# A change to a kernel

A Trainium2 kernel in raw Bass. Each change is traced through the code before it is run; then its result is given, and at the end why.

## The inputs

From the reference program:

~~~python
kernel_name = 'mk_seq_postln_d1_jaxref_r4_5e6651'
_drawn_inputs = setup_inputs
def setup_inputs(seed: int=0):
    np.random.seed(seed)
    _w = jnp.asarray
    def _L0_attn_setup():
        import math
        import jax, jax.numpy as jnp
        import numpy as np
        B, S, DIM, HEADS = (1, 512, 256, 16)
        HEAD_DIM = DIM // HEADS
        key = jax.random.key(seed)
        ks = jax.random.split(key, 6)
        scale = DIM ** (-0.5)
        x = jax.random.normal(ks[0], (B, S, DIM), jnp.float32)
        wq = jax.random.normal(ks[1], (DIM, DIM), jnp.float32) * scale
        wk = jax.random.normal(ks[2], (DIM, DIM), jnp.float32) * scale
        wv = jax.random.normal(ks[3], (DIM, DIM), jnp.float32) * scale
        wo = jax.random.normal(ks[4], (DIM, DIM), jnp.float32) * scale
        pope_bias = -jax.random.uniform(ks[5], (HEADS, HEAD_DIM), jnp.float32) * 3.0
        return {'x': x, 'wq': wq, 'wk': wk, 'wv': wv, 'wo': wo, 'pope_bias': pope_bias}
    _L0_attn_in = _L0_attn_setup()
    def _L0_ffn_setup():
        import math
        import jax, jax.numpy as jnp
        import numpy as np
        D_MODEL = 256
        D_HIDDEN = 1024
        N_EXPERTS = 8
        TOP_K = 2
        CAPACITY_FACTOR = 1.25
        key = jax.random.key(seed)
        ks = jax.random.split(key, 8)
        s = 0.02
        x = jax.random.normal(ks[0], (4, 512, D_MODEL), dtype=jnp.float32)
        router_w = jax.random.normal(ks[1], (D_MODEL, N_EXPERTS), dtype=jnp.float32) * s
        router_b = jnp.zeros((N_EXPERTS,), dtype=jnp.float32)
        w1 = jax.random.normal(ks[2], (N_EXPERTS, D_MODEL, D_HIDDEN), dtype=jnp.float32) * s
        b1 = jnp.zeros((N_EXPERTS, D_HIDDEN), dtype=jnp.float32)
        w2 = jax.random.normal(ks[3], (N_EXPERTS, D_HIDDEN, D_MODEL), dtype=jnp.float32) * s
        b2 = jnp.zeros((N_EXPERTS, D_MODEL), dtype=jnp.float32)
        return {'x': x, 'router_w': router_w, 'router_b': router_b, 'w1': w1, 'b1': b1, 'w2': w2, 'b2': b2}
    _L0_ffn_in = _L0_ffn_setup()
    _d = {'L0_attn_x': _L0_attn_in['x'], 'L0_attn_wq': _L0_attn_in['wq'], 'L0_attn_wk': _L0_attn_in['wk'], 'L0_attn_wv': _L0_attn_in['wv'], 'L0_attn_wo': _L0_attn_in['wo'], 'L0_attn_pope_bias': _L0_attn_in['pope_bias'], 'L0_ffn_router_w': _L0_ffn_in['router_w'], 'L0_ffn_router_b': _L0_ffn_in['router_b'], 'L0_ffn_w1': _L0_ffn_in['w1'], 'L0_ffn_b1': _L0_ffn_in['b1'], 'L0_ffn_w2': _L0_ffn_in['w2'], 'L0_ffn_b2': _L0_ffn_in['b2']}
    _x0 = _d['L0_attn_x']
    _d['L0_attn_x'] = jax.random.normal(jax.random.fold_in(jax.random.key(seed), 1), (4, 1024, 256), dtype=_x0.dtype)
    del _x0
    return _d
def setup_inputs(seed=0):
    import zlib
    import numpy as np
    out = dict(_drawn_inputs(seed))
    spreads = {'L0_ffn_router_b': (0.0, 0.473), 'L0_ffn_b1': (0.0, 0.8), 'L0_ffn_b2': (0.0, 0.4)}
    factors = {}
    for name, (base, spread) in spreads.items():
        noise = np.random.default_rng([zlib.crc32(name.encode()), seed]).standard_normal(out[name].shape)
        drawn = base * np.exp(spread * noise) if base else spread * noise
        out[name] = jnp.asarray(drawn.astype(out[name].dtype))
    for name, factor in factors.items():
        out[name] = (out[name] * factor).astype(out[name].dtype)
    return out
~~~

## The kernel

This version passes the check below. Parts that the changes do not touch are left out, as marked.

~~~python
from contextlib import ExitStack
import concourse.bass as bass
from concourse import mybir
F32 = mybir.dt.float32
F32R = mybir.dt.float32r
BF16 = mybir.dt.bfloat16
I32 = mybir.dt.int32
ALU = mybir.AluOpType
ACT = mybir.ActivationFunctionType
AX = mybir.AxisListType
P = 128
BATCH, SEQ, DIM, HEADS = 4, 1024, 256, 16
HD = DIM // HEADS
EXPERTS, HIDDEN = 8, 1024
TOKENS = BATCH * SEQ
CAP = -(-TOKENS * 5 // (EXPERTS * 4))
SLOTS = EXPERTS * CAP
EPS = 1e-5
PI = 3.1415927410125732
KC = DIM // P
TB = SEQ // P
GH = 4
GROUPS = HEADS // GH
HALF = SEQ // 2
STEPS = 2 * TB
NG = BATCH * GROUPS
NSTEP = NG * STEPS
ROWS = 3 * 2 * HD
BOUND = 60.0
# ... lines 30 to 35 stand in the diff
    def put(s, job):
        at.setdefault(s, []).append(job)
# ... lines 38 to 42 left out
    for grp in range(0, NG - 2, 2):
# ... lines 44 to 59 left out
TAIL = {
    False: dict(project=(8, 9, 11, 12), rstd=14, norm=15, turn=(19, 21, 23, 26), router=(20, 22, 25, 28),
                exp=29, top=30, place=31),
    True: dict(project=(4, 5, 6, 7), rstd=8, norm=9, turn=(10, 12, 14, 16), router=(11, 13, 15, 17),
# ... lines 64 to 70 stand in the diff
    for s in range(first, last + 1):
        for job in jobs.get(s, ()):
# ... lines 73 to 98 stand in the diff
        br = sb("br", [P, EXPERTS])
        tri_f = sb("tri_f", [P, P])
# ... lines 101 to 103 left out
        blocks = sb("blocks", [P, P], BF16)
        square = sb("square", [P, HALF], BF16)
# ... lines 106 to 123 stand in the diff
        prob = [sb(f"prob{i}", [P, 2 * HALF]) for i in range(NPB)]
        oraw = sb("oraw", [P, HALF])
# ... lines 126 to 132 stand in the diff
        x1T = sb("x1T", [P, 2, KC, P])
        rt = sb("rt", [P, 12, TB, EXPERTS])
        rs = sb("rs", [P, 16, TB])
        mask = sb("mask", [P, TB, EXPERTS], BF16)
        before = sb("before", [P, EXPERTS], BF16)
# ... lines 138 to 141 left out
        spsum = [ctx.enter_context(nc.psum_tensor(f"spsum{i}", [P, 2, HALF], F32)) for i in range(NSB)]
        opsum = ctx.enter_context(nc.psum_tensor("opsum", [P, HALF], F32))
        misc = ctx.enter_context(nc.psum_tensor("misc", [P, HALF], F32))
        s_wqk, s_trig, s_wv = sem("s_wqk"), sem("s_trig"), sem("s_wv")
# ... lines 146 to 152 stand in the diff
        s_full, s_free = sem("s_misc_full"), sem("s_misc_free")
        s_abs, s_soft = sem("s_abs"), sem("s_soft")
        s_split = sem("s_split")
        s_store = [sem(f"s_store{i}") for i in range(4)]
        s_square, s_over, s_flag = sem("s_square"), sem("s_over"), sem("s_flag")
        s_fill = [sem(f"s_fill{i}") for i in range(2)]
        s_score, s_exp, s_pv = sem("s_score"), sem("s_exp"), sem("s_pv")
        s_ofree, s_norm, s_aT = sem("s_ofree"), sem("s_onorm"), sem("s_aT")
        s_var, s_rstd, s_x1 = sem("s_var"), sem("s_rstd"), sem("s_x1")
        s_logit, s_gexp, s_mask, s_idx = sem("s_logit"), sem("s_gexp"), sem("s_mask"), sem("s_idx")
# ... lines 163 to 169 stand in the diff
        def tail_at(s, what):
            for b in range(BATCH):
                if s == STEPS * GROUPS * (b + 1) + TAIL[b == BATCH - 1][what]:
                    return b
            return None
# ... lines 175 to 184 stand in the diff
            sp.dma_start(br[:], br_d.to_broadcast((P, EXPERTS))).then_inc(s_const, 16)
            sp.dma_start(ident[:], ident_d).then_inc(s_const, 16)
# ... lines 187 to 194 stand in the diff
                    sp.wait_ge(s_store[i], 32 * (grp // 2 + 1))
                if grp >= 2:
                    sp.wait_ge(s_score, 2 * STEPS * (grp - 1))
                for qk, stack, terms in ((0, qst, (0, 0, 1)), (1, kst, (0, 1, 0))):
                    for r, part in enumerate(terms):
                        sp.dma_start(stack[par][2 * HD * r:2 * HD * (r + 1)].bitcast(F32),
# ... lines 201 to 207 stand in the diff
                    sp.wait_ge(g_free, (GEN + 2) * (grp + 1))
                    sp.wait_ge(s_fill[par], 112 * (grp // 2 + 1))
# ... lines 210 to 213 left out
            def gather_heads(blk):
                b, g, qh = blk // (2 * GROUPS), blk // 2 % GROUPS, blk % 2
                sp.wait_ge(s_norm, blk + 1)
                if b and blk % (2 * GROUPS) == 0:
                    sp.wait_ge(s_full, number["project", b - 1, 3] + 1)
                for j in range(GH):
# ... lines 220 to 226 stand in the diff
                b = grp // GROUPS
                if grp:
                    gather_heads(2 * grp - 1)
                if 1 <= grp < NG - 1:
# ... lines 231 to 249 stand in the diff
                u = 4 * c + i
                pool.wait_ge(s_raw, u + 1)
                if u:
                    pool.wait_ge(s_full, number["norms", (u - 1) // 4, (u - 1) % 4] + 1)
                pool.tensor_tensor(square[:], raw[:], raw[:], ALU.mult).then_inc(s_square, 1)
# ... lines 255 to 258 left out
                for part in range(2):
                    pool.dma_start(
                        split_d[qk, b, part, 8 * ct:8 * ct + 8, :, HALF * half:HALF * (half + 1)]
                        .rearrange("h (d t) n -> (h d) t n", t=2),
# ... lines 263 to 272 stand in the diff
                            disp_d, bass.IndirectOffsetOnAxis(ap=scatter_idx[:, k, t:t + 1], axis=0),
                            res[:, t, :], None, bounds_check=SLOTS - 1,
                            oob_is_err=False).then_inc(s_scat, 16)
            def normalise(blk):
                pool.wait_ge(s_sums, blk + 1)
# ... lines 278 to 289 stand in the diff
                    if job[0] == "place":
                        scatter(job[1])
            pool.wait_ge(s_scat, 16 * 2 * TB * BATCH)
            pool.wait_ge(s_x1d, 16 * BATCH)
        @block.scalar
        def _(act):
            done = [0]
# ... lines 297 to 303 left out
            def softplus(u):
                act.wait_ge(s_abs, u + 1)
                chained(act.activation(soft[:], soft[:], ACT.Exp))
                act.activation(soft[:], soft[:], ACT.Ln, bias=1.0).then_inc(s_soft, 1)
            def rstd_guess(b):
# ... lines 309 to 314 stand in the diff
            for s in range(first, last + 1):
                if 0 <= s < NSTEP:
                    for u in (2 * s, 2 * s + 1):
                        act.wait_ge(s_score, u + 1)
                        if u >= NPB:
                            act.wait_ge(s_pv, (u - NPB) // 2 + 1)
                        act.activation(prob[u % NPB][:], spsum[u % NSB][:].rearrange("p a n -> p (a n)"),
                                       ACT.Exp, scale=HD ** -0.5).then_inc(s_exp, 1)
# ... lines 323 to 328 stand in the diff
                    gates_exp(b)
        @block.tensor
        def _(pe):
# ... lines 332 to 334 left out
            def run(job):
                kind, c, i = (*job, 0)[:3]
                begin(job)
                if kind == "qk":
                    ct, qk, half = c % KC, i % 2, i // 2
# ... lines 340 to 451 left out
        def _(dve):
            links = [0]
            def link(ins):
                links[0] += 1
                ins.then_inc(s_chain, 1)
                dve.wait_ge(s_chain, links[0])
            counts = {}
            def tell(ins, s):
                counts[s.name] = counts.get(s.name, 0) + 1
                ins.then_inc(s, 1)
                dve.wait_ge(s, counts[s.name])
            link(dve.memset(ones_col[:], 1.0))
# ... lines 464 to 470 stand in the diff
            link(dve.scalar_tensor_tensor(ang[:, 2, :], ang[:, 1, :], -1.0, ang[:, 1, :], ALU.mult, ALU.min))
# ... lines 472 to 491 left out
            def split_unit(c, i):
                ct, qk, half = c % KC, i % 2, i // 2
# ... lines 494 to 500 stand in the diff
                                       table[:, :, HALF * half:HALF * (half + 1)], ALU.mult))
                if u >= 2:
                    v = u - 2
                    dve.wait_ge(s_store[v % 4], 32 * (v // 4 + 1))
                tell(dve.tensor_copy(split[u % 2][:, 0], emb[:]), s_hi)
            def read_out(job):
# ... lines 507 to 516 left out
                elif kind == "norms":
                    qk, half = i % 2, i // 2
# ... lines 519 to 529 left out
                    tell_flag()
# ... lines 531 to 541 stand in the diff
                elif kind == "turn":
# ... lines 543 to 560 left out
            def norm(b):
# ... lines 562 to 568 stand in the diff
                tell(ins, s_x1)
            def top_two(b):
                dve.wait_ge(s_gexp, b + 1)
# ... lines 572 to 577 stand in the diff
                    link(dve.tensor_tensor(rt[:, 7], g, wide(rs[:, 3 + k, :]), ALU.is_equal))
# ... lines 579 to 587 left out
            def slots(b):
# ... lines 589 to 593 left out
                for k in range(2):
                    link(dve.tensor_tensor(rt[:, 10], rt[:, 4 + k], rt[:, 8], ALU.mult))
# ... lines 596 to 604 stand in the diff
                        if b:
                            dve.wait_ge(s_scat, 16 * 2 * TB * b)
                    ins = dve.tensor_tensor(scatter_idx[:, k, :], rs[:, 8, :], rs[:, 9, :], ALU.add)
# ... lines 608 to 654 left out
def newton(dve, link, lnt):
    link(dve.tensor_tensor(lnt[:, 3, :], lnt[:, 2, :], lnt[:, 2, :], ALU.mult))
# ... lines 657 to 799 stand in the diff
            def link(ins):
# ... lines 801 to 850 stand in the diff
def kernel(L0_attn_x, L0_attn_wq, L0_attn_wk, L0_attn_wv, L0_attn_wo, L0_attn_pope_bias,
# ... lines 852 to 864 left out
    arrays = {
# ... lines 866 to 878 left out
        "trig": np.ascontiguousarray(np.tile(trig, (P // HD, 1, 1))),
        "ident": np.eye(P, dtype=np.float32),
        "tri": np.triu(np.ones((P, P), np.float32)),
# ... lines 882 to 887 stand in the diff
            for n, a in arrays.items()]
# ... lines 889 to 892 left out
~~~

## The check

Each version is built for the chip and then run in the instruction-level simulator with its race detector on. The run must end, and the outputs must be finite and agree with the reference within bounds. A version can fail by a data race, a semaphore race, a deadlock, NaN or inf, wrong values, a read of memory that it has not written, or a refusal by the build. The simulator fills memory that was never written with NaN and refuses most reads of bytes that still belong to an earlier tile. The race detector takes semaphore waits and drains, with what follows from them, as order. Queue order serves between TensorE's matmuls and transposes, except in the row-tile case below; on another engine it does not order a compute instruction's write after an earlier compute instruction's read, whatever the distance. It also counts as data races, when nothing orders them, two engines on one PSUM bank and 32-partition quadrant, reads included; two matmuls from different row tiles of one tiling mode into one bank and quadrant; and two Pool instructions in which different Q7 cores both read or both write the same 16 partitions, the cores being counted from each operand's start partition. A wait on an engine's compute instruction covers its earlier compute instructions. Most reads of SBUF or PSUM bytes last written under another tensor's name are refused, padding included.

## Change 1, to the kernel above

~~~diff
--- before.py
+++ after.py
@@ -30,6 +30,9 @@
 ST = CAP // P
 HK = HIDDEN // P
 CH = CAP // 2
+GATES = DIM
+TOKEN = DIM + EXPERTS
+WIDE = TOKEN + 1
 OOB = 2 * SLOTS
 def misc_schedule():
     at = {}
@@ -64,7 +67,7 @@
                exp=18, top=19, place=20),
 }
 def build(nc, x_d, xT_d, wq_d, wk_d, wv_d, wo_d, bias_d, wr_d, br_d, w1_d, b1_d, w2_d, b2_d,
-          trig_d, ident_d, tri_d, blocks_d, rev_d, base_d, out):
+          trig_d, ident_d, tri_d, blocks_d, rev_d, base_d, blank_d, number_d, tile_d, out):
     jobs = misc_schedule()
     first, last = min(jobs), NSTEP + TAIL[True]["place"] + 1
     number, n = {}, 0
@@ -73,26 +76,36 @@
             number[job] = n
             n += 1
     split_d = nc.dram_tensor("split_scratch", (2, BATCH, 2, HEADS, 2 * HD, SEQ), F32).ap()
-    disp_d = nc.dram_tensor("dispatched", (SLOTS, DIM), F32).ap()
-    x1_d = nc.dram_tensor("x1_scratch", (TOKENS, DIM), F32).ap()
-    eo_d = nc.dram_tensor("expert_out", (SLOTS, DIM), F32).ap()
+    disp_d = nc.dram_tensor("dispatched", (SLOTS, WIDE), F32).ap()
+    sum_d = nc.dram_tensor("sum_scratch", (TOKENS + CAP, DIM), F32).ap()
     with ExitStack() as both:
         sb2 = lambda name, shape, dt=F32: both.enter_context(nc.sbuf_tensor(name, shape, dt))
         ident = sb2("ident", [P, P])
-        gather_idx = sb2("gather_idx", [P, BATCH * TB, 2], I32)
-        gate_w = sb2("gate_w", [P, BATCH * TB, 2])
+        area_k = sb2("area_k", [P, KC * 2 * SEQ])
+        area_q = sb2("area_q", [P, GH, SEQ], F32R)
+        area_s = sb2("area_s", [P, 2 * 2 * 2 * HALF], F32R)
+        areas = (area_k, area_q, area_s)
         attention(nc, jobs, number, first, last, x_d, xT_d, wq_d, wk_d, wv_d, wo_d, bias_d, wr_d,
-                  br_d, trig_d, ident_d, tri_d, blocks_d, rev_d, base_d, split_d, disp_d,
-                  x1_d, ident, gather_idx, gate_w)
-        experts(nc, w1_d, b1_d, w2_d, b2_d, disp_d, x1_d, eo_d, ident, gather_idx, gate_w, out)
+                  br_d, trig_d, ident_d, tri_d, blocks_d, rev_d, base_d, blank_d, number_d, w1_d,
+                  w2_d, split_d, disp_d, sum_d, ident, areas)
+        experts(nc, w1_d, b1_d, w2_d, b2_d, tile_d, disp_d, sum_d, ident, areas, out)
+def weight_views(areas):
+    area_k, area_q, area_s = areas
+    raw1 = area_k[:, 0:KC * HIDDEN].rearrange("p (k n) -> p k n", k=KC)
+    raw2 = area_k[:, KC * HIDDEN:].rearrange("p (k n) -> p k n", k=HK)
+    w1s = area_s[:].rearrange("p (s k n) -> p s k n", s=2, k=KC)
+    w2s = area_q[:].rearrange("p (s a) n -> p s (a n)", s=2).rearrange("p s (k n) -> p s k n", k=HK)
+    return raw1, raw2, w1s, w2s
 def attention(nc, jobs, number, first, last, x_d, xT_d, wq_d, wk_d, wv_d, wo_d, bias_d, wr_d, br_d,
-              trig_d, ident_d, tri_d, blocks_d, rev_d, base_d, split_d, disp_d, x1_d,
-              ident, gather_idx, gate_w):
+              trig_d, ident_d, tri_d, blocks_d, rev_d, base_d, blank_d, number_d, w1_d, w2_d,
+              split_d, disp_d, sum_d, ident, areas):
     with ExitStack() as ctx:
         sb = lambda name, shape, dt=F32: ctx.enter_context(nc.sbuf_tensor(name, shape, dt))
         sem = lambda name: ctx.enter_context(nc.semaphore(name))
-        qtrig = sb("qtrig", [P, 2, SEQ])
-        ktrig = sb("ktrig", [P, KC, 2, SEQ])
+        area_k, area_q, area_s = areas
+        qtrig = sb("qtrig", [P, 2, SEQ])[:]
+        ktrig = area_k[:].rearrange("p (k t n) -> p k t n", k=KC, t=2)
+        raw1, raw2, w1s, w2s = weight_views(areas)
         wqkv = sb("wqkv", [P, 3, KC, DIM])
         woT = sb("woT", [P, KC, DIM])
         wr = sb("wr", [P, KC, EXPERTS])
@@ -106,18 +119,20 @@
         ones_col = sb("ones_col", [P, 1])
         rev = sb("rev", [P, TB, EXPERTS])
         slot_base = sb("slot_base", [P, TB, EXPERTS])
-        zeros = sb("zeros", [P, DIM])
+        blank = sb("blank", [P, WIDE])
+        token_no = sb("token_no", [P, BATCH * TB])
         ang = sb("ang", [P, 6, KC])
-        xT = sb("xT", [P, KC, SEQ])
+        xT = sb("xT", [P, KC, SEQ])[:]
         raw = sb("raw", [P, HALF])
         soft = sb("soft", [P, HALF])
         emb = sb("emb", [P, 2, HALF])
-        split = [sb(f"split{i}", [P, 2, 2, HALF], F32R) for i in range(2)]
+        split = [area_s[:, 4 * HALF * i:4 * HALF * (i + 1)].rearrange("p (s t n) -> p s t n", s=2, t=2)
+                 for i in range(2)]
         tops = sb("tops", [P, 4])
         top2 = sb("top2", [P, 3])
         over = sb("over", [P, 1])
         flags = sb("flags", [1, NG // 2], I32)
-        qst = [sb(f"qst{i}", [ROWS + 1, GH, SEQ], F32R) for i in range(2)]
+        qst = [area_q[0:ROWS + 1], sb("qst1", [ROWS + 1, GH, SEQ], F32R)[:]]
         kst = [sb(f"kst{i}", [ROWS + 1, GH, SEQ], F32R) for i in range(2)]
         val = [sb(f"val{i}", [P, TB, HEADS, HD + 1]) for i in range(2)]
         NPB, NSB = 4, 3
@@ -126,7 +141,7 @@
         oden = sb("oden", [P, HALF])
         onorm = sb("onorm", [P, HALF])
         aT = sb("aT", [P, KC, SEQ])
-        res = sb("res", [P, TB, DIM])
+        res = sb("res", [P, TB, WIDE])
         stats = sb("stats", [P, TB, 6])
         mv = sb("mv", [P, TB, 2])
         lnt = sb("lnt", [P, 5, TB])
@@ -146,7 +161,7 @@
         s_setup, s_sums = sem("s_setup"), sem("s_sums")
         s_raw, s_hi = sem("s_raw"), sem("s_hi")
         s_const, s_xT, s_res, s_zero = sem("s_const"), sem("s_xT"), sem("s_res"), sem("s_zero")
-        s_init = sem("s_init")
+        s_blank, s_w0, s_whi = sem("s_blank"), sem("s_w0"), sem("s_whi")
         s_chain = sem("s_chain")
         s_actchain = sem("s_actchain")
         s_angle, s_sin = sem("s_angle"), sem("s_sin")
@@ -163,7 +178,7 @@
         s_scat, s_x1d = sem("s_scat"), sem("s_x1d")
         g_full, g_free, g_row = sem("s_gen_full"), sem("s_gen_free"), sem("s_gen_row")
         GEN = 2 * GH * TB
-        NCONST = 8
+        NCONST = 9
         block = ctx.enter_context(nc.Block())
         def jobs_at(s):
             return jobs.get(s, ())
@@ -175,10 +190,11 @@
         @block.sync
         def _(sp):
             sp.dma_start(wqkv[:, 0], wq_d).then_inc(s_wqk, 16)
-            sp.dma_start(xT[:], xT_d[0]).then_inc(s_xT, 16)
+            sp.dma_start(xT, xT_d[0]).then_inc(s_xT, 16)
             sp.dma_start(wqkv[:, 1], wk_d).then_inc(s_wqk, 16)
             sp.dma_start(ang[:, 0, :], bias_d).then_inc(s_trig, 16)
-            sp.dma_start(qtrig[:], trig_d).then_inc(s_trig, 16)
+            sp.dma_start(qtrig, trig_d).then_inc(s_trig, 16)
+            sp.dma_start(blank[:], blank_d).then_inc(s_blank, 16)
             sp.dma_start(wqkv[:, 2], wv_d).then_inc(s_wv, 16)
             sp.dma_start(woT[:], wo_d).then_inc(s_const, 16)
             sp.dma_start(wr[:], wr_d).then_inc(s_const, 16)
@@ -187,8 +203,9 @@
             sp.dma_start(tri_f[:], tri_d).then_inc(s_const, 16)
             sp.dma_start(blocks_f[:], blocks_d).then_inc(s_const, 16)
             sp.dma_start(rev[:].rearrange("p t e -> p (t e)"), rev_d).then_inc(s_const, 16)
+            sp.dma_start(token_no[:], number_d).then_inc(s_const, 16)
             sp.dma_start(slot_base[:].rearrange("p t e -> p (t e)"), base_d).then_inc(s_const, 16)
-            sp.dma_start(res[:], x_d[0]).then_inc(s_res, 16)
+            sp.dma_start(res[:, :, 0:DIM], x_d[0]).then_inc(s_res, 16)
             def fill(grp):
                 b, h0, par = grp // GROUPS, GH * (grp % GROUPS), grp % 2
                 for i in range(4):
@@ -201,7 +218,7 @@
                                      split_d[qk, b, part, h0:h0 + GH].rearrange("h r n -> r h n")
                                      ).then_inc(s_fill[par], 16)
                 sp.dma_start(qst[par][ROWS:ROWS + 1].bitcast(F32),
-                             zeros[0:GH * SEQ // DIM, :]).then_inc(s_fill[par], 16)
+                             blank[0:GH * SEQ // DIM, 0:DIM]).then_inc(s_fill[par], 16)
                 sp.wait_ge(s_flag, grp // 2 + 1)
                 flag = sp.value_load(flags[0:1, grp // 2:grp // 2 + 1], min_val=0, max_val=P)
                 with sp.If(flag > 0):
@@ -220,7 +237,7 @@
                     r = (g % 2) * GH * HD + HD * j
                     sp.dma_start(aT[r:r + HD, g // 2, HALF * qh:HALF * (qh + 1)],
                                  onorm[32 * j:32 * j + HD, :]).then_inc(s_aT, 16)
-            sp.wait_ge(s_init, 1)
+            sp.wait_ge(s_blank, 16)
             fill(0)
             fill(1)
             for grp in range(NG):
@@ -231,19 +248,26 @@
                     fill(grp + 1)
                 if grp % GROUPS == 1 and b < BATCH - 1:
                     sp.wait_ge(s_full, number["qk", 2 * b + 1, 3] + 1)
-                    sp.dma_start(xT[:], xT_d[b + 1]).then_inc(s_xT, 16)
+                    sp.dma_start(xT, xT_d[b + 1]).then_inc(s_xT, 16)
                 if grp % GROUPS == 3 and b:
                     sp.wait_ge(s_scat, 16 * 2 * TB * b)
                     sp.wait_ge(s_x1d, 16 * b)
-                    sp.dma_start(res[:], x_d[b]).then_inc(s_res, 16)
+                    sp.dma_start(res[:, :, 0:DIM], x_d[b]).then_inc(s_res, 16)
                 gather_heads(2 * grp)
+                if grp == NG - 2:
+                    sp.wait_ge(s_hi, NG * 2)
+                    sp.dma_start(raw1, w1_d[0].rearrange("(k p) n -> p k n", p=P)).then_inc(s_w0, 16)
+                    sp.dma_start(raw2, w2_d[0].rearrange("(k p) n -> p k n", p=P)).then_inc(s_w0, 16)
             gather_heads(2 * NG - 1)
         @block.gpsimd
         def _(pool):
             def clear_slots():
-                pool.wait_ge(s_init, 1)
-                pool.dma_start(disp_d.rearrange("(p t) d -> p t d", p=P),
-                               zeros[:].unsqueeze(1).to_broadcast((P, SLOTS // P, DIM))
+                pool.wait_ge(s_blank, 16)
+                pool.dma_start(disp_d.rearrange("(t p) d -> p t d", p=P),
+                               blank[:].unsqueeze(1).to_broadcast((P, SLOTS // P, WIDE))
+                               ).then_inc(s_zero, 16)
+                pool.dma_start(sum_d[TOKENS:].rearrange("(t p) d -> p t d", p=P),
+                               blank[:, 0:DIM].unsqueeze(1).to_broadcast((P, ST, DIM))
                                ).then_inc(s_zero, 16)
             def store_split(c, i):
                 b, ct, qk, half = c // KC, c % KC, i % 2, i // 2
@@ -263,10 +287,10 @@
                         split[u % 2][:, part].bitcast(F32)).then_inc(s_store[i], 16)
             def scatter(b):
                 pool.wait_ge(s_x1, b + 1)
-                pool.dma_start(x1_d[b * SEQ:(b + 1) * SEQ].rearrange("(t p) d -> p t d", p=P),
-                               res[:]).then_inc(s_x1d, 16)
+                pool.dma_start(sum_d[b * SEQ:(b + 1) * SEQ].rearrange("(t p) d -> p t d", p=P),
+                               res[:, :, 0:DIM]).then_inc(s_x1d, 16)
                 pool.wait_ge(s_idx, b + 1)
-                pool.wait_ge(s_zero, 16)
+                pool.wait_ge(s_zero, 32)
                 for t in range(TB):
                     for k in range(2):
                         pool.indirect_dma_start(
@@ -278,12 +302,18 @@
                 if blk:
                     pool.wait_ge(s_aT, 16 * GH * blk)
                 pool.tensor_tensor(onorm[:], oraw[:], oden[:], ALU.mult).then_inc(s_norm, 1)
+            def weight_remainders():
+                for n, (raw_w, parts_w) in enumerate(((raw1, w1s), (raw2, w2s))):
+                    pool.wait_ge(s_whi, n + 1)
+                    pool.tensor_tensor(parts_w[:, 1], raw_w, parts_w[:, 0].bitcast(F32), ALU.subtract)
             for s in range(first, last + 1):
                 for job in jobs_at(s - 2):
                     if job[0] == "qk":
                         store_split(*job[1:])
                 if s == 0:
                     clear_slots()
+                if s == NSTEP + 3:
+                    weight_remainders()
                 if TB <= s - 2 <= NSTEP and (s - 2) % TB == 0:
                     normalise((s - 2) // TB - 1)
                 for job in jobs_at(s):
@@ -309,6 +339,13 @@
                 act.wait_ge(s_var, b + 1)
                 chained(act.activation(lnt[:, 1, :], lnt[:, 0, :], ACT.Ln))
                 act.activation(lnt[:, 2, :], lnt[:, 1, :], ACT.Exp, scale=-0.5).then_inc(s_rstd, 1)
+            def weight_halves():
+                act.wait_ge(s_w0, 32)
+                for i in range(4):
+                    act.wait_ge(s_store[i], 32 * NG // 2)
+                act.copy(w1s[:, 0], raw1).then_inc(s_whi, 1)
+                act.wait_ge(s_score, 2 * STEPS * (NG - 1))
+                act.copy(w2s[:, 0], raw2).then_inc(s_whi, 1)
             def gates_exp(b):
                 act.wait_ge(s_logit, b + 1)
                 act.activation(rt[:, 1], rt[:, 1], ACT.Exp).then_inc(s_gexp, 1)
@@ -323,6 +360,8 @@
                 for job in jobs_at(s - 1):
                     if job[0] == "qk":
                         softplus(4 * job[1] + job[2])
+                if s == NSTEP + 3:
+                    weight_halves()
                 if (b := tail_at(s, "rstd")) is not None:
                     rstd_guess(b)
                 if (b := tail_at(s, "exp")) is not None:
@@ -464,7 +503,6 @@
             link(dve.memset(opsum[:], 0.0))
             for i in range(2):
                 link(dve.memset(kst[i][ROWS:ROWS + 1].bitcast(F32), 1.0))
-            tell(dve.memset(zeros[:], 0.0), s_init)
             dve.wait_ge(s_trig, 32)
             link(dve.tensor_scalar(ang[:, 1, :], ang[:, 0, :], -2 * PI, 0.0, ALU.max, ALU.min))
             link(dve.tensor_scalar(ang[:, 1, :], ang[:, 1, :], PI, None, ALU.add))
@@ -494,7 +532,7 @@
                 u = 4 * c + i
                 dve.wait_ge(s_soft, u + 1)
                 tell(dve.scalar_tensor_tensor(raw[:], raw[:], 0.0, soft[:], ALU.max, ALU.add), s_raw)
-                table = qtrig[:] if qk == 0 else ktrig[:, ct]
+                table = qtrig if qk == 0 else ktrig[:, ct]
                 if u:
                     dve.wait_ge(s_split, u)
                 link(dve.tensor_tensor(emb[:], raw[:].unsqueeze(1).to_broadcast((P, 2, HALF)),
@@ -531,11 +569,11 @@
                 elif kind == "project":
                     if i == 0:
                         dve.wait_ge(s_res, 16 * (c + 1))
-                    r = res[:, 2 * i:2 * i + 2, :]
+                    r = res[:, 2 * i:2 * i + 2, 0:DIM]
                     tell(dve.tensor_tensor(r, misc[:].rearrange("p (t d) -> p t d", t=2), r, ALU.add),
                          s_free)
                     for t in (2 * i, 2 * i + 1):
-                        link(dve.bn_stats(stats[:, t, :], res[:, t, :]))
+                        link(dve.bn_stats(stats[:, t, :], res[:, t, 0:DIM]))
                         link(dve.bn_aggr(mv[:, t, :], stats[:, t, :]))
                     if i == 3:
                         tell(dve.tensor_scalar(lnt[:, 0, :], mv[:, :, 1], EPS, None, ALU.add), s_var)
@@ -562,7 +600,7 @@
                 dve.wait_ge(s_rstd, b + 1)
                 newton(dve, link, lnt)
                 for t in range(TB):
-                    ins = dve.tensor_scalar(res[:, t, :], res[:, t, :], mv[:, t, 0:1], lnt[:, 4, t:t + 1],
+                    ins = dve.tensor_scalar(res[:, t, 0:DIM], res[:, t, 0:DIM], mv[:, t, 0:1], lnt[:, 4, t:t + 1],
                                             ALU.subtract, ALU.mult)
                     if t < TB - 1:
                         link(ins)
@@ -572,6 +610,8 @@
                 link(dve.tensor_reduce(rs[:, 1, :], rt[:, 1], AX.X, ALU.add))
                 link(dve.reciprocal(rs[:, 2, :], rs[:, 1, :]))
                 link(dve.tensor_tensor(rt[:, 2], rt[:, 1], wide(rs[:, 2, :]), ALU.mult))
+                link(dve.tensor_copy(res[:, :, GATES:GATES + EXPERTS], rt[:, 2]))
+                link(dve.tensor_copy(res[:, :, TOKEN], token_no[:, TB * b:TB * (b + 1)]))
                 for k in range(2):
                     g, pick = rt[:, 2 + k], rt[:, 4 + k]
                     link(dve.tensor_reduce(rs[:, 3 + k, :], g, AX.X, ALU.max))
@@ -596,9 +636,6 @@
                     link(dve.tensor_reduce(rs[:, 7, :], rt[:, 10], AX.X, ALU.add))
                     link(dve.tensor_tensor(rt[:, 11], rt[:, 10], rt[:, 9], ALU.mult))
                     link(dve.tensor_reduce(rs[:, 8, :], rt[:, 11], AX.X, ALU.add))
-                    link(dve.tensor_tensor(gate_w[:, TB * b:TB * (b + 1), k], rs[:, 3 + k, :], rs[:, 7, :],
-                                           ALU.mult))
-                    link(dve.tensor_copy(gather_idx[:, TB * b:TB * (b + 1), k], rs[:, 8, :]))
                     link(dve.tensor_scalar(rs[:, 9, :], rs[:, 7, :], -float(OOB), float(OOB),
                                            ALU.mult, ALU.add))
                     if k == 0:
@@ -657,143 +694,183 @@
     link(dve.tensor_tensor(lnt[:, 3, :], lnt[:, 3, :], lnt[:, 0, :], ALU.mult))
     link(dve.tensor_scalar(lnt[:, 3, :], lnt[:, 3, :], -0.5, 1.5, ALU.mult, ALU.add))
     link(dve.tensor_tensor(lnt[:, 4, :], lnt[:, 2, :], lnt[:, 3, :], ALU.mult))
-def experts(nc, w1_d, b1_d, w2_d, b2_d, disp_d, x1_d, eo_d, ident, gather_idx, gate_w, out):
-    NT = BATCH * TB
+def experts(nc, w1_d, b1_d, w2_d, b2_d, tile_d, disp_d, sum_d, ident, areas, out):
+    TERMS = ((0, 0), (0, 1), (1, 0))
     with ExitStack() as ctx:
         sb = lambda name, shape, dt=F32: ctx.enter_context(nc.sbuf_tensor(name, shape, dt))
         sem = lambda name: ctx.enter_context(nc.semaphore(name))
-        w1 = [sb(f"w1_{i}", [P, KC, HIDDEN]) for i in range(2)]
-        w2 = [sb(f"w2_{i}", [P, HK, DIM]) for i in range(2)]
+        raw1, raw2, w1s_0, w2s_0 = weight_views(areas)
+        w1s = [w1s_0, sb("w1s", [P, 2, KC, HIDDEN], F32R)[:]]
+        w2s = [w2s_0, sb("w2s", [P, 2, HK, DIM], F32R)[:]]
         b1 = sb("b1", [P, EXPERTS, HK])
         b2 = sb("b2", [P, EXPERTS, DIM])
-        rows = [sb(f"rows{i}", [P, ST, DIM]) for i in range(2)]
-        xe = [sb(f"xe{i}", [P, KC, CAP]) for i in range(2)]
-        hid = [sb(f"hid{i}", [P, HK, CAP]) for i in range(1)]
+        tile_no = sb("tile_no", [P, ST])
+        rows = [sb(f"rows{i}", [P, ST, WIDE]) for i in range(2)]
+        extra = sb("extra", [P, ST])
+        add_idx = [sb(f"add_idx{i}", [P, ST], I32) for i in range(2)]
+        xe = [sb(f"xe{i}", [P, 2, KC, CAP], F32R) for i in range(2)]
+        NH = 3
+        hraw = [sb(f"hraw{i}", [P, CAP]) for i in range(NH)]
+        hid = sb("hid", [P, 2 * HK * CAP], F32R)
+        hids = hid[:].rearrange("p (s k n) -> p s k n", s=2, k=HK)
+        biased = [sb(f"biased{i}", [P, DIM]) for i in range(2)]
         eo = [sb(f"eo{i}", [P, ST, DIM]) for i in range(2)]
-        NR = 4
-        got = [sb(f"got{i}", [P, 2, DIM]) for i in range(NR)]
-        x1 = [sb(f"x1_{i}", [P, TB, DIM]) for i in range(2)]
+        area_k = areas[0]
+        half = KC * SEQ
+        y = [area_k[:, half * i:half * (i + 1)].rearrange("p (t d) -> p t d", t=TB) for i in range(2)]
+        y += [sb(f"y{i}", [P, TB, DIM])[:] for i in range(2, BATCH)]
         stats = sb("stats2", [P, TB, 6])
-        mv = sb("mv2", [P, TB, 2])
-        lnt = sb("lnt2", [P, 5, TB])
+        mv = sb("mv2", [P, BATCH, TB, 2])
+        lnt = sb("lnt2", [P, 6, TB])
+        scale = sb("scale2", [P, BATCH, TB])
+        shift = sb("shift2", [P, BATCH, TB])
         hp = [ctx.enter_context(nc.psum_tensor(f"hp{i}", [P, 2, HALF], F32)) for i in range(2)]
         yp = [ctx.enter_context(nc.psum_tensor(f"yp{i}", [P, HALF], F32)) for i in range(2)]
         tp = [ctx.enter_context(nc.psum_tensor(f"tp{i}", [P, HALF], F32)) for i in range(2)]
-        s_bias = sem("s_bias")
-        s_w = [sem(f"s_w{i}") for i in range(2)]
+        s_bias, s_w = sem("s_bias"), sem("s_w")
+        s_whi, s_wlo = sem("s_whi2"), sem("s_wlo2")
         s_rows = [sem(f"s_rows{i}") for i in range(2)]
-        s_turn, s_turned = sem("s_turn"), sem("s_turned")
-        s_h, s_gelu = sem("s_h"), sem("s_gelu")
-        s_y, s_yout = sem("s_y"), sem("s_yout")
-        s_eo = [sem(f"s_eo{i}") for i in range(2)]
-        s_got = [sem(f"s_got{i}") for i in range(NR)]
-        s_x1l = [sem(f"s_x1l{i}") for i in range(2)]
-        s_used = sem("s_used")
-        s_var, s_rstd, s_done, s_out = sem("s_var2"), sem("s_rstd2"), sem("s_done"), sem("s_out")
+        s_turn, s_xhi, s_turned = sem("s_turn"), sem("s_xhi"), sem("s_turned")
+        s_h, s_gelu, s_hhi, s_hid = sem("s_h"), sem("s_gelu"), sem("s_hhi"), sem("s_hid")
+        s_y, s_biased, s_eo, s_add = sem("s_y"), sem("s_biased"), sem("s_eo"), sem("s_add")
+        s_index = sem("s_index")
+        s_load, s_var, s_rstd = sem("s_load"), sem("s_var2"), sem("s_rstd2")
+        s_scale, s_done, s_donea, s_out = sem("s_scale"), sem("s_done"), sem("s_done_act"), sem("s_out")
         s_chain, s_actchain = sem("s_chain2"), sem("s_actchain2")
         block = ctx.enter_context(nc.Block())
+        TURNS = ((0, 1), (2,), (3,), (4,), ())
         @block.sync
         def _(sp):
-            def load(e):
-                p = e % 2
+            def load_rows(e):
                 if e >= 2:
-                    sp.wait_ge(s_y, ST * (e - 1))
-                sp.dma_start(rows[p][:], disp_d[e * CAP:(e + 1) * CAP].rearrange("(t p) d -> p t d", p=P)
-                             ).then_inc(s_rows[p], 16)
-                sp.dma_start(w1[p][:], w1_d[e].rearrange("(k p) n -> p k n", p=P)).then_inc(s_w[p], 16)
-                sp.dma_start(w2[p][:], w2_d[e].rearrange("(k p) n -> p k n", p=P)).then_inc(s_w[p], 16)
-            load(0)
+                    sp.wait_ge(s_eo, ST * (e - 1))
+                sp.dma_start(rows[e % 2][:], disp_d[e * CAP:(e + 1) * CAP].rearrange("(t p) d -> p t d", p=P)
+                             ).then_inc(s_rows[e % 2], 16)
+            def load_weights(e):
+                if e >= 2:
+                    sp.wait_ge(s_wlo, 2 * (e - 1))
+                sp.dma_start(raw1, w1_d[e].rearrange("(k p) n -> p k n", p=P)).then_inc(s_w, 16)
+                sp.dma_start(raw2, w2_d[e].rearrange("(k p) n -> p k n", p=P)).then_inc(s_w, 16)
+            load_rows(0)
             sp.dma_start(b1[:], b1_d).then_inc(s_bias, 16)
+            sp.dma_start(tile_no[:], tile_d).then_inc(s_bias, 16)
+            load_weights(1)
+            load_rows(1)
             sp.dma_start(b2[:].rearrange("p e d -> p (e d)"), b2_d.to_broadcast((P, EXPERTS * DIM))
                          ).then_inc(s_bias, 16)
-            load(1)
-            for e in range(EXPERTS):
-                if e >= 1 and e + 1 < EXPERTS:
-                    load(e + 1)
-                sp.wait_ge(s_yout, ST * (e + 1))
-                sp.dma_start(eo_d[e * CAP:(e + 1) * CAP].rearrange("(t p) d -> p t d", p=P),
-                             eo[e % 2][:]).then_inc(s_eo[e % 2], 16)
-                if e < 2:
-                    sp.dma_start(x1[e][:], x1_d[e * SEQ:(e + 1) * SEQ].rearrange("(t p) d -> p t d", p=P)
-                                 ).then_inc(s_x1l[e], 16)
+            for e in range(2, EXPERTS):
+                load_weights(e)
+                load_rows(e)
+            sp.wait_ge(s_add, 16 * ST * EXPERTS)
+            for b in range(BATCH):
+                sp.dma_start(y[b], sum_d[b * SEQ:(b + 1) * SEQ].rearrange("(t p) d -> p t d", p=P)
+                             ).then_inc(s_load, 16)
             for b in range(BATCH):
                 sp.wait_ge(s_done, b + 1)
-                sp.dma_start(out[b].rearrange("(t p) d -> p t d", p=P), x1[b % 2][:]).then_inc(s_out, 16)
-                if b + 2 < BATCH:
-                    sp.wait_ge(s_out, 16 * (b + 1))
-                    sp.dma_start(x1[b % 2][:],
-                                 x1_d[(b + 2) * SEQ:(b + 3) * SEQ].rearrange("(t p) d -> p t d", p=P)
-                                 ).then_inc(s_x1l[b % 2], 16)
+                sp.wait_ge(s_donea, b + 1)
+                sp.dma_start(out[b].rearrange("(t p) d -> p t d", p=P), y[b]).then_inc(s_out, 16)
             sp.wait_ge(s_out, 16 * BATCH)
         @block.gpsimd
         def _(pool):
-            for i in range(2):
-                pool.wait_ge(s_eo[i], 16 * EXPERTS // 2)
-            for t in range(NT):
-                if t >= NR:
-                    pool.wait_ge(s_used, t - NR + 1)
-                for k in range(2):
+            def weight_remainders(e):
+                for n, (raw_w, parts_w) in enumerate(((raw1, w1s[e % 2]), (raw2, w2s[e % 2]))):
+                    pool.wait_ge(s_whi, 2 * (e - 1) + n + 1)
+                    pool.tensor_tensor(parts_w[:, 1], raw_w, parts_w[:, 0].bitcast(F32),
+                                       ALU.subtract).then_inc(s_wlo, 1)
+            for e in range(EXPERTS):
+                if e + 1 < EXPERTS:
+                    weight_remainders(e + 1)
+                pool.wait_ge(s_index, e + 1)
+                if e:
+                    pool.wait_ge(s_add, 16 * ST * e)
+                for t in range(ST):
+                    pool.wait_ge(s_eo, ST * e + t + 1)
                     pool.indirect_dma_start(
-                        got[t % NR][:, k, :], None, eo_d,
-                        bass.IndirectOffsetOnAxis(ap=gather_idx[:, t, k:k + 1], axis=0),
-                        bounds_check=SLOTS - 1, oob_is_err=False).then_inc(s_got[t % NR], 16)
+                        sum_d, bass.IndirectOffsetOnAxis(ap=add_idx[e % 2][:, t:t + 1], axis=0),
+                        eo[e % 2][:, t, :], None, bounds_check=TOKENS + CAP - 1,
+                        compute_op=ALU.add).then_inc(s_add, 16)
         @block.tensor
         def _(pe):
-            turns = 0
-            def turn(e):
-                nonlocal turns
+            def turn(e, t):
+                n = ST * e + t
                 pe.wait_ge(s_rows[e % 2], 16 * (e // 2 + 1))
-                for t in range(ST):
-                    if turns >= 2:
-                        pe.wait_ge(s_turned, turns - 1)
-                    for k in range(KC):
-                        ins = pe.transpose(tp[turns % 2][:, P * k:P * (k + 1)],
-                                           rows[e % 2][:, t, P * k:P * (k + 1)], ident[:])
-                    ins.then_inc(s_turn, 1)
-                    turns += 1
-            turn(0)
+                if n >= 2:
+                    pe.wait_ge(s_turned, n - 1)
+                for k in range(KC):
+                    ins = pe.transpose(tp[n % 2][:, P * k:P * (k + 1)],
+                                       rows[e % 2][:, t, P * k:P * (k + 1)], ident[:])
+                ins.then_inc(s_turn, 1)
+            for t in range(ST):
+                turn(0, t)
             for e in range(EXPERTS):
-                pe.wait_ge(s_w[e % 2], 32 * (e // 2 + 1))
+                if e:
+                    pe.wait_ge(s_wlo, 2 * e)
                 pe.wait_ge(s_turned, ST * (e + 1))
                 for m in range(HK):
                     n = HK * e + m
                     if n >= 2:
                         pe.wait_ge(s_gelu, n - 1)
                     for k in range(KC):
-                        for h in range(2):
-                            ins = pe.matmul(hp[n % 2][:, h, 0:CH], w1[e % 2][:, k, P * m:P * (m + 1)],
-                                            xe[e % 2][:, k, CH * h:CH * (h + 1)],
-                                            start=k == 0, stop=k == KC - 1)
+                        for i, (a, b) in enumerate(TERMS):
+                            for h in range(2):
+                                ins = pe.matmul(hp[n % 2][:, h, 0:CH],
+                                                w1s[e % 2][:, b, k, P * m:P * (m + 1)],
+                                                xe[e % 2][:, a, k, CH * h:CH * (h + 1)],
+                                                start=k == 0 and i == 0, stop=k == KC - 1 and i == 2)
                     ins.then_inc(s_h, 1)
-                if e + 1 < EXPERTS:
-                    turn(e + 1)
-                pe.wait_ge(s_gelu, HK * (e + 1))
                 for t in range(ST):
+                    if e + 1 < EXPERTS:
+                        for tt in TURNS[t]:
+                            turn(e + 1, tt)
                     n = ST * e + t
                     if n >= 2:
-                        pe.wait_ge(s_yout, n - 1)
+                        pe.wait_ge(s_biased, n - 1)
                     for m in range(HK):
-                        ins = pe.matmul(yp[n % 2][:, 0:DIM], hid[0][:, m, P * t:P * (t + 1)],
-                                        w2[e % 2][:, m, :], start=m == 0, stop=m == HK - 1)
+                        if t == 0:
+                            pe.wait_ge(s_hid, HK * e + m + 1)
+                        for i, (a, b) in enumerate(TERMS):
+                            ins = pe.matmul(yp[n % 2][:, 0:DIM], hids[:, a, m, P * t:P * (t + 1)],
+                                            w2s[e % 2][:, b, m, :], start=m == 0 and i == 0,
+                                            stop=m == HK - 1 and i == 2)
                     ins.then_inc(s_y, 1)
         @block.scalar
         def _(act):
-            done = [0]
-            act.wait_ge(s_bias, 32)
+            def weight_half(e, n):
+                raw_w, parts_w = ((raw1, w1s[e % 2]), (raw2, w2s[e % 2]))[n]
+                act.wait_ge(s_w, 32 * e)
+                if e >= 2:
+                    act.wait_ge(s_y, ST * (e - 1))
+                act.copy(parts_w[:, 0], raw_w).then_inc(s_whi, 1)
+            act.wait_ge(s_bias, 48)
             for e in range(EXPERTS):
                 for m in range(HK):
                     n = HK * e + m
                     act.wait_ge(s_h, n + 1)
-                    if m == 0 and e:
-                        act.wait_ge(s_y, ST * e)
-                    act.activation(hid[0][:, m, :].rearrange("p (h n) -> p h n", h=2), hp[n % 2][:, :, 0:CH],
+                    if n >= NH:
+                        act.wait_ge(s_hid, n - NH + 1)
+                    act.activation(hraw[n % NH][:].rearrange("p (h n) -> p h n", h=2), hp[n % 2][:, :, 0:CH],
                                    ACT.Gelu, bias=b1[:, e, m:m + 1]).then_inc(s_gelu, 1)
+                    if e + 1 < EXPERTS and m in (2, 4):
+                        weight_half(e + 1, m // 2 - 1)
+                for t in range(ST):
+                    act.wait_ge(s_biased, ST * e + t + 1)
+                    if t == 0 and e >= 2:
+                        act.wait_ge(s_add, 16 * ST * (e - 1))
+                    act.mul(eo[e % 2][:, t, :], biased[(ST * e + t) % 2][:],
+                            rows[e % 2][:, t, GATES + e:GATES + e + 1]).then_inc(s_eo, 1)
             act.preload_act_table_set("natural_log_exp_and_others")
+            def normalise(b):
+                act.wait_ge(s_scale, b + 1)
+                for t in range(TB // 2, TB):
+                    ins = act.activation(y[b][:, t, :], y[b][:, t, :], ACT.Identity,
+                                         bias=shift[:, b, t:t + 1], scale=scale[:, b, t:t + 1])
+                ins.then_inc(s_donea, 1)
             for b in range(BATCH):
                 act.wait_ge(s_var, b + 1)
                 act.activation(lnt[:, 1, :], lnt[:, 0, :], ACT.Ln).then_inc(s_actchain, 1)
                 act.wait_ge(s_actchain, b + 1)
                 act.activation(lnt[:, 2, :], lnt[:, 1, :], ACT.Exp, scale=-0.5).then_inc(s_rstd, 1)
+                normalise(b)
         @block.vector
         def _(dve):
             links = [0]
@@ -801,50 +878,66 @@
                 links[0] += 1
                 ins.then_inc(s_chain, 1)
                 dve.wait_ge(s_chain, links[0])
-            turns = 0
-            def turned(e):
-                nonlocal turns
+            def turned(e, t):
+                n = ST * e + t
+                if t == 0 and e >= 2:
+                    dve.wait_ge(s_h, HK * (e - 1))
+                dve.wait_ge(s_turn, n + 1)
+                src = tp[n % 2][:, 0:DIM].rearrange("p (k n) -> p k n", k=KC)
+                hi, lo = (xe[e % 2][:, i, :, P * t:P * (t + 1)] for i in range(2))
+                dve.tensor_copy(hi, src).then_inc(s_xhi, 1)
+                dve.wait_ge(s_xhi, n + 1)
+                dve.tensor_tensor(lo, src, hi.bitcast(F32), ALU.subtract).then_inc(s_turned, 1)
+            def index(e):
+                dve.wait_ge(s_rows[e % 2], 16 * (e // 2 + 1))
+                token = rows[e % 2][:, :, TOKEN]
+                if e >= 2:
+                    dve.wait_ge(s_add, 16 * ST * (e - 1))
+                link(dve.scalar_tensor_tensor(extra[:], token, float(TOKENS), tile_no[:], ALU.is_ge, ALU.mult))
+                dve.tensor_tensor(add_idx[e % 2][:], extra[:], token, ALU.add).then_inc(s_index, 1)
+                dve.wait_ge(s_index, e + 1)
+            for t in range(ST):
+                turned(0, t)
+            dve.wait_ge(s_bias, 48)
+            for e in range(EXPERTS):
+                for m in range(HK):
+                    n = HK * e + m
+                    dve.wait_ge(s_gelu, n + 1)
+                    if m == 0 and e:
+                        dve.wait_ge(s_y, ST * e)
+                    dve.tensor_copy(hids[:, 0, m], hraw[n % NH][:]).then_inc(s_hhi, 1)
+                    dve.wait_ge(s_hhi, n + 1)
+                    dve.tensor_tensor(hids[:, 1, m], hraw[n % NH][:], hids[:, 0, m].bitcast(F32),
+                                      ALU.subtract).then_inc(s_hid, 1)
+                    if m == 1:
+                        index(e)
                 for t in range(ST):
-                    if t == 0 and e >= 2:
-                        dve.wait_ge(s_h, HK * (e - 1))
-                    dve.wait_ge(s_turn, turns + 1)
-                    dve.tensor_copy(xe[e % 2][:, :, P * t:P * (t + 1)],
-                                    tp[turns % 2][:, 0:DIM].rearrange("p (k n) -> p k n", k=KC)
-                                    ).then_inc(s_turned, 1)
-                    turns += 1
-            turned(0)
-            dve.wait_ge(s_bias, 32)
-            for e in range(EXPERTS):
-                if e + 1 < EXPERTS:
-                    turned(e + 1)
-                if e >= 2:
-                    dve.wait_ge(s_eo[e % 2], 16 * (e // 2))
-                for t in range(ST):
+                    if e + 1 < EXPERTS:
+                        for tt in TURNS[t]:
+                            turned(e + 1, tt)
                     n = ST * e + t
                     dve.wait_ge(s_y, n + 1)
-                    dve.tensor_tensor(eo[e % 2][:, t, :], yp[n % 2][:, 0:DIM], b2[:, e, :], ALU.add
-                                      ).then_inc(s_yout, 1)
+                    if n >= 2:
+                        dve.wait_ge(s_eo, n - 1)
+                    dve.tensor_tensor(biased[n % 2][:], yp[n % 2][:, 0:DIM], b2[:, e, :], ALU.add
+                                      ).then_inc(s_biased, 1)
             for b in range(BATCH):
-                dve.wait_ge(s_x1l[b % 2], 16 * (b // 2 + 1))
+                dve.wait_ge(s_load, 16 * (b + 1))
                 for t in range(TB):
-                    n = TB * b + t
-                    dve.wait_ge(s_got[n % NR], 32 * (n // NR + 1))
-                    row = x1[b % 2][:, t, :]
-                    link(dve.scalar_tensor_tensor(row, got[n % NR][:, 0, :], gate_w[:, n, 0:1], row,
-                                                  ALU.mult, ALU.add))
-                    dve.scalar_tensor_tensor(row, got[n % NR][:, 1, :], gate_w[:, n, 1:2], row,
-                                             ALU.mult, ALU.add).then_inc(s_used, 1)
-                    dve.wait_ge(s_used, n + 1)
-                    link(dve.bn_stats(stats[:, t, :], row))
-                    link(dve.bn_aggr(mv[:, t, :], stats[:, t, :]))
-                dve.tensor_scalar(lnt[:, 0, :], mv[:, :, 1], EPS, None, ALU.add).then_inc(s_var, 1)
+                    link(dve.bn_stats(stats[:, t, :], y[b][:, t, :]))
+                    link(dve.bn_aggr(mv[:, b, t, :], stats[:, t, :]))
+                dve.tensor_scalar(lnt[:, 0, :], mv[:, b, :, 1], EPS, None, ALU.add).then_inc(s_var, 1)
                 dve.wait_ge(s_var, b + 1)
                 dve.wait_ge(s_rstd, b + 1)
                 newton(dve, link, lnt)
-                for t in range(TB):
-                    ins = dve.tensor_scalar(x1[b % 2][:, t, :], x1[b % 2][:, t, :], mv[:, t, 0:1],
-                                            lnt[:, 4, t:t + 1], ALU.subtract, ALU.mult)
-                    if t < TB - 1:
+                link(dve.tensor_copy(scale[:, b], lnt[:, 4, :]))
+                dve.scalar_tensor_tensor(shift[:, b], mv[:, b, :, 0], -1.0, scale[:, b], ALU.mult, ALU.mult
+                                         ).then_inc(s_scale, 1)
+                dve.wait_ge(s_scale, b + 1)
+                for t in range(TB // 2):
+                    ins = dve.tensor_scalar(y[b][:, t, :], y[b][:, t, :], scale[:, b, t:t + 1],
+                                            shift[:, b, t:t + 1], ALU.mult, ALU.add)
+                    if t < TB // 2 - 1:
                         link(ins)
                 ins.then_inc(s_done, 1)
                 dve.wait_ge(s_done, b + 1)
@@ -882,6 +975,9 @@
         "blocks": np.kron(np.eye(P // HD, dtype=np.float32), np.ones((HD, HD), np.float32)),
         "rev": np.tile(EXPERTS - e, (P, TB)).astype(np.float32),
         "base": np.tile(e * CAP - 1, (P, TB)).astype(np.float32),
+        "blank": np.pad(TOKENS + np.arange(P, dtype=np.float32)[:, None], ((0, 0), (TOKEN, 0))),
+        "number": np.arange(TOKENS, dtype=np.float32).reshape(BATCH * TB, P).T.copy(),
+        "tile": np.tile(P * np.arange(ST, dtype=np.float32), (P, 1)),
     }
     nc = bacc.Bacc("TRN2", target_bir_lowering=False, num_devices=1)
     args = [nc.dram_tensor(f"in_{n}", a.shape, mybir.dt.from_np(a.dtype), kind="ExternalInput").ap()
~~~

### Trace

1. Hunks in order.
   - Constants: GATES=256, TOKEN=264, WIDE=265.
   - `build`: three new inputs, `disp_d` [5120,265], `sum_d` [4736,256], and `area_k`, `area_q`, `area_s` shared by both phases.
   - `attention`: ktrig, split and qst[0] become area views. zeros becomes `blank`, s_init becomes s_blank, and token_no is added with NCONST 9. res widens to 265.
   - SP loads expert 0's weights at grp 14 (s_w0).
   - Pool clears two DRAM areas (s_zero 32) and computes weight remainders. ACT makes weight halves (s_whi).
   - DVE writes gates and token number into res. gate_w and gather_idx go.
   - `experts`: split F32R operands, gating on ACT, accumulate-scatter into `sum_d`, final norm shared by DVE and ACT with new semaphores.
   - Inputs blank, number, tile.

2. Space. CAP is 4096*5/32 = 640 and ST is 5. The expert phase in KiB: areas and ident 48.5, w1s 16, w2s 16, b1 and b2 8.3, rows 10.4, xe 20, hraw 7.5, hid 40, biased 2, eo 10, y2 and y3 16, small about 1. That is about 196 against 208. Attention loses zeros and gains 265-wide rows and expert-area padding only, so growth is small. PSUM in experts is 4+2+2 = 8 banks.

3. Inputs. `np.pad` of a [128,1] column by 264 on the left gives [128,265], with column 264 = 4096+p. "number" gives 128*(8b+t)+p at [p, 8b+t]. "tile" gives 128*t. Dict order base, blank, number, tile matches the arguments. The SP constants on s_const are woT, wr, br, ident, tri, blocks, rev, number, base: nine, as NCONST says.

4. Does removing s_init lose the order for the `kst` ones rows? fill still waits on `s_store[i]`. Those stores follow s_hi, a DVE increment later than the memsets, so the order survives. The blank row DMA reads only after `sp.wait_ge(s_blank, 16)`, and columns 0:256 are zero.

5. Weights over ktrig. SP waits `s_hi` ≥ 32. There are 8 chunks of 4 units, so 32 is the last, and each table read precedes its s_hi through `link`. fill(15) already needed all chunk-7 stores, so no new cycle arises.

6. Weights over split and qst[0]. ACT waits s_store[i] ≥ 32*16//2 = 256 = 8 chunks of 32. For area_q it waits s_score ≥ 32*15 = 480, every score of groups 0 to 14, and group 14 is the last user of parity 0. Pool waits s_whi before each remainder. Pool's last remainder has no increment, so expert 0 relies on the end of the Block, whose code is not printed.

7. res. DVE writes gate columns for batch b after s_res 16*(b+1). SP issued that load only after s_scat 256*b and s_x1d 16*b, so scatter(b-1) has read its rows. The x1 store reads columns 0:256, disjoint from the gate writes. Hidden lines between the k loop and `slots` could alter rs[3+k]; the printed lines show the maximum of rt[:, 2 + k], and rt[:,2] is what is now dispatched.

8. Index. An empty slot has token 4096+p and adds 128*t, reaching at most 4735, the bound of `TOKENS + CAP - 1`. Its gate columns are 0. A token meets one expert once, so rows within one expert are distinct. Between experts `pool.wait_ge(s_add, 16 * ST * e)` orders the accumulates, as the Trainium skill asks for accumulating DMAs on the same bytes. Each such wait is on the complete total, since later ones are not yet issued.

9. Expert weights. e=1: act waits s_w 32, pool s_whi 1 and 2, PE s_wlo 2. e=2: SP waits s_wlo 2 and reloads raw; ACT waits s_w 64 and s_y 5, so w1s[0] and w2s[0] are idle. e=7: PE waits s_wlo 14. The two loads of an expert share s_w but only 32*e is waited for, and the next pair is issued after s_wlo, so no mixing.

10. Rows and turns. load_rows(2) waits s_eo 5, after transposes, index and gating of expert 0. PE turn n=5 waits s_turned 4, n=6 waits 5, n=7 waits 6; DVE performs 5 and 6 before y(0), so no cycle. xe for expert 2 waits s_h 8, which closes its reuse.

11. Hidden path. hraw of n=3 waits s_hid 1. hids of expert 1 waits s_y 5. Each hi part has its own wait (s_hhi, s_xhi) before the subtraction. yp of n=2 waits s_biased 1; biased of n=2 waits s_eo 1; eo of e=2 waits s_add 80. add_idx[0] at e=2 waits s_add 80 too. All slots close.

12. Progress at e=2: ACT at m=2 needs s_w 96. SP issues that after s_wlo 4 and, before it, s_eo 5. Pool gives s_wlo 4 from ACT's work in e=1. No cycle appears.

13. Final loads. SP waits s_add 640, then runs
   `for b in range(BATCH): sp.dma_start(y[b], ...).then_inc(s_load, 16)`
   with no wait between the four. Raw readers of area_k are finished: remainders(7) → s_wlo 14 → PE → s_eo → s_add. So the overwrite itself is ordered.

14. Is `dve.wait_ge(s_load, 16 * (b + 1))` met only by load b? At b=0 four DMAs are in flight, each adding up to 16 to one semaphore. Values of 16 can be made of 8 from y[0] and 8 from y[1]. The Trainium skill states that completion is not FIFO per issuing engine and that two DMAs in flight sharing one semaphore can satisfy a wait before the first has landed. The same holds at 32 and 48; only 64 is a full total. The next line, `dve.bn_stats(stats[:, t, :], y[b][:, t, :])`, reads y[0] on that wait alone. The removed code had `s_x1l[b % 2]`, one semaphore per buffer, and that separation has gone.

15. Does another line close it? ACT's normalise depends on s_scale, which depends on the same DVE wait. SP waits only s_done afterwards. Nothing orders load 0 before load 1, so the suspicion stands.

16. Remaining tail. lnt reuse by ACT is ordered through s_var after s_rstd. Halves t 0..3 on DVE and 4..7 on ACT are disjoint, and the store waits on both s_done and s_donea. s_out is waited for only at 64.

17. Weighing. The printed lines before the final phase show nothing open, apart from the Block end and what the left-out lines hold. The s_load waits at 16, 32 and 48 can be met by increments of different loads on any schedule that issues the four together, and the program always does. The forecast is a semaphore race at `s_load`, with the unordered read of y[b] as its consequence.

Verdict before the run: it fails with a semaphore race (chance of passing: 24 in 100).

### Result

The version failed with a semaphore race.

~~~text
SemaphoreRace: DVE (I-16348) waits for semaphore $168 s_load >= 16, which can be met by SP (I-13107) (incremented it to 16) and also by SP (I-13110) (incremented it to 64): on hardware the wait may pass after either.
~~~

## Trying a fix

Step 14 found it: the DVE wait `s_load >= 16` is the b=0 wait, I-13107 (to 16) fits the load of `y[0]` and I-13110 (to 64) that of `y[3]`. Each load needs its own semaphore, keeping all four in flight; waiting for 64 would give up that overlap.

~~~diff
--- before.py
+++ after.py
@@ -735,5 +735,6 @@
         s_y, s_biased, s_eo, s_add = sem("s_y"), sem("s_biased"), sem("s_eo"), sem("s_add")
         s_index = sem("s_index")
-        s_load, s_var, s_rstd = sem("s_load"), sem("s_var2"), sem("s_rstd2")
+        s_load = [sem(f"s_load{i}") for i in range(BATCH)]
+        s_var, s_rstd = sem("s_var2"), sem("s_rstd2")
         s_scale, s_done, s_donea, s_out = sem("s_scale"), sem("s_done"), sem("s_done_act"), sem("s_out")
         s_chain, s_actchain = sem("s_chain2"), sem("s_actchain2")
@@ -765,5 +766,5 @@
             for b in range(BATCH):
                 sp.dma_start(y[b], sum_d[b * SEQ:(b + 1) * SEQ].rearrange("(t p) d -> p t d", p=P)
-                             ).then_inc(s_load, 16)
+                             ).then_inc(s_load[b], 16)
             for b in range(BATCH):
                 sp.wait_ge(s_done, b + 1)
@@ -923,5 +924,5 @@
                                       ).then_inc(s_biased, 1)
             for b in range(BATCH):
-                dve.wait_ge(s_load, 16 * (b + 1))
+                dve.wait_ge(s_load[b], 16)
                 for t in range(TB):
                     link(dve.bn_stats(stats[:, t, :], y[b][:, t, :]))
~~~

Each `s_load[b]` receives 16 from one DMA only, so its wait at 16 means that `y[b]` has landed, and no other load can meet it. ACT's half follows through `s_scale`. Three more semaphores are needed; the message numbers this one 168, below the 256 of the core. The other shared DMA semaphores are waited for at full totals, or the DMAs that a wait does not count are issued only after the increments that it counts. What remains is a fault that the first hid, perhaps at the Block end or in the values. Chance of passing: 88 in 100.

The patched version passed the check.

The pass confirms that one semaphore per load removes the race on `s_load`; the patched version was not run on a chip. The patch cures the fault: `y[b]` has landed when its wait passes, all four loads stay in flight, and nothing of the change is given up. Waiting for 64 would also have kept the four loads in flight; it would have given up only the work on an earlier batch while later loads are still running. The forecast's line on full totals rests partly on left-out lines, such as the waits on `s_const` and `s_wqk`. No other printed place needs mending.

## Why change 1 failed

The deciding rule is on the Trainium skill's page "DMA: Bandwidth & Descriptors": only a DMA's full 16 shows that its data has landed, and when two DMAs in flight share one semaphore, the second one's increments can fill the count that the wait for the first asks for. Before the change, each of the two `s_x1l` semaphores had one load in flight, since SP waited for `s_done` and `s_out` before the next load. On a chip, `bn_stats` could read bytes not yet loaded.

The trace in hindsight. Step 14 decided it, and step 15 rightly found no later line that orders the loads.

One statement in step 15 is false: "SP waits only s_done afterwards". The loop also has `sp.wait_ge(s_donea, b + 1)`, as step 16 gives. The conclusion is unaffected, because both waits come after DVE's read.

Step 2 is also wrong that the attention phase gains only wider rows and area padding. The three areas are as large as the tensors they replace, `blank` takes the place of `zeros`, `token_no` is added, and `gather_idx` and `gate_w` go. Together these make the attention phase slightly smaller, so there is no growth, not even the small one that the step concludes.

The recounts hold: about 196 KiB, `s_hi` 32, `s_store` 256, `s_score` 480, index limit 4735, `s_add` 640.

Step 6 rested on the unprinted end of the Block for Pool's last remainder, and step 7 on left-out lines around `rs[3 + k]`. The patched version keeps both places unchanged and passes, so the check raises nothing there. The run showed no second fault.

To carry over. When a change issues several DMAs together on one semaphore, check whether each wait needs the full total of everything that may then be in flight. If increments that the wait did not count are ordered neither after the wait nor after the increments it counted, give each DMA its own semaphore, wait for the full total, or issue the later DMA only after the wait.
